# Running-maximum attention pooling interleaved with the second layer norm, and a reordered gate softmax

A Trainium2 kernel in raw Bass, reviewed for correctness before it was run.

## The reference

~~~python
import numpy as np
import jax
import jax.numpy as jnp
def _softmax(x, axis=-1):
    return jax.nn.softmax(x, axis=axis)
def _gelu(x):
    return jax.nn.gelu(x, approximate=True)
def _silu(x):
    return jax.nn.silu(x)
def _sigmoid(x):
    return jax.nn.sigmoid(x)
def _layernorm(x, axis=-1, eps=1e-05):
    m = jnp.mean(x, axis=axis, keepdims=True)
    v = jnp.var(x, axis=axis, keepdims=True)
    return (x - m) / jnp.sqrt(v + eps)
def _scatter_add(tgt, idx, src, axis=0):
    return tgt.at[idx].add(src)
def _segment_sum(src, seg, n):
    return jax.ops.segment_sum(src, seg, n)
kernel_name = 'mk_gps_d1_gnn_r8_112815'
def setup_inputs(seed: int=0):
    np.random.seed(seed)
    _w = jnp.asarray
    def _rec_inputs():
        import jax
        import jax.numpy as jnp
        _gk = jax.random.key(seed)
        x = -0.0002117 + 1 * jax.random.normal(jax.random.fold_in(_gk, 1), (1250, 512), jnp.float32)
        _s = jax.random.randint(jax.random.fold_in(_gk, 2), (10000,), 0, 1250, jnp.int32)
        _d = jax.random.randint(jax.random.fold_in(_gk, 3), (10000,), 0, 1250, jnp.int32)
        _loop = jnp.arange(1250, dtype=jnp.int32)
        src = jnp.concatenate([_s, _d, _loop])
        dst = jnp.concatenate([_d, _s, _loop])
        _o = jnp.argsort(dst, stable=True)
        src = src[_o]
        dst = dst[_o]
        edge_weight = jax.random.uniform(jax.random.fold_in(_gk, 12), (21250,), jnp.float32, 0.0, 0.999999)
        return (x, src, dst, edge_weight)
    x, src, dst, edge_weight = _rec_inputs()
    def _L0_gnn_setup():
        import jax, jax.numpy as jnp
        import numpy as np
        N_NODES = 6250
        N_EDGES = 200000
        IN_F = 512
        OUT_F = 512
        key = jax.random.key(seed)
        k1, k2, k3, k4, k5 = jax.random.split(key, 5)
        input = jax.random.normal(k1, (N_NODES, IN_F), dtype=jnp.float32)
        edge_index = jax.random.randint(k2, (2, N_EDGES), 0, N_NODES, dtype=jnp.int64)
        edge_vals = jax.random.uniform(k3, (N_EDGES,), dtype=jnp.float32)
        stdv = 1.0 / np.sqrt(OUT_F)
        weight = jax.random.uniform(k4, (IN_F, OUT_F), dtype=jnp.float32, minval=-stdv, maxval=stdv)
        bias = jax.random.uniform(k5, (OUT_F,), dtype=jnp.float32, minval=-stdv, maxval=stdv)
        return {'input': input, 'edge_index': edge_index, 'edge_vals': edge_vals, 'weight': weight, 'bias': bias}
    _L0_gnn_all = _L0_gnn_setup()
    _L0_gnn_in = {k: v for k, v in _L0_gnn_all.items() if k in ('weight', 'bias')}
    del _L0_gnn_all
    def _L0_mix_setup():
        import jax, jax.numpy as jnp
        import numpy as np
        DIM = 512
        HEADS = 8
        DIM_HEAD = 64
        SLICE = 32
        INNER = HEADS * DIM_HEAD
        key = jax.random.key(seed)
        ks = jax.random.split(key, 8)
        B, N = (8, 1024)
        s = 0.02
        return {'x': jax.random.normal(ks[0], (B, N, DIM), dtype=jnp.float32), 'W_in': jax.random.normal(ks[1], (DIM, INNER), dtype=jnp.float32) * s, 'b_in': jnp.zeros((INNER,), dtype=jnp.float32), 'Wq': jax.random.normal(ks[2], (DIM_HEAD, SLICE), dtype=jnp.float32) * s, 'Wk': jax.random.normal(ks[3], (DIM_HEAD, SLICE), dtype=jnp.float32) * s, 'Wv': jax.random.normal(ks[4], (DIM_HEAD, DIM_HEAD), dtype=jnp.float32) * s, 'W_out': jax.random.normal(ks[5], (INNER, DIM), dtype=jnp.float32) * s, 'b_out': jnp.zeros((DIM,), dtype=jnp.float32)}
    _L0_mix_all = _L0_mix_setup()
    _L0_mix_in = {k: v for k, v in _L0_mix_all.items() if k in ('W_in', 'b_in', 'Wq', 'Wk', 'Wv', 'W_out', 'b_out')}
    del _L0_mix_all
    def _L0_ffn_setup():
        import jax, jax.numpy as jnp
        import numpy as np
        B, S, D = (32, 512, 512)
        E, H, O, K = (8, 256, 512, 2)
        key = jax.random.key(seed)
        ks = jax.random.split(key, 5)
        sc = lambda k, shape, scale: jax.random.normal(k, shape, jnp.float32) * scale
        return {'x': sc(ks[0], (B, S, D), 1.0), 'attn_w': sc(ks[1], (D, 1), 0.05), 'attn_b': jnp.zeros((1,), jnp.float32), 'gate_w': sc(ks[2], (D, E), 0.05), 'gate_b': jnp.zeros((E,), jnp.float32), 'w1': sc(ks[3], (E, D, H), 0.02), 'b1': jnp.zeros((E, H), jnp.float32), 'w2': sc(ks[4], (E, H, O), 0.02), 'b2': jnp.zeros((E, O), jnp.float32)}
    _L0_ffn_all = _L0_ffn_setup()
    _L0_ffn_in = {k: v for k, v in _L0_ffn_all.items() if k in ('attn_w', 'attn_b', 'gate_w', 'gate_b', 'w1', 'b1', 'w2', 'b2')}
    del _L0_ffn_all
    return {'x': x, 'src': src, 'dst': dst, 'edge_weight': edge_weight, 'L0_gnn_weight': _L0_gnn_in['weight'], 'L0_gnn_bias': _L0_gnn_in['bias'], 'L0_mix_W_in': _L0_mix_in['W_in'], 'L0_mix_b_in': _L0_mix_in['b_in'], 'L0_mix_Wq': _L0_mix_in['Wq'], 'L0_mix_Wk': _L0_mix_in['Wk'], 'L0_mix_Wv': _L0_mix_in['Wv'], 'L0_mix_W_out': _L0_mix_in['W_out'], 'L0_mix_b_out': _L0_mix_in['b_out'], 'L0_ffn_attn_w': _L0_ffn_in['attn_w'], 'L0_ffn_attn_b': _L0_ffn_in['attn_b'], 'L0_ffn_gate_w': _L0_ffn_in['gate_w'], 'L0_ffn_gate_b': _L0_ffn_in['gate_b'], 'L0_ffn_w1': _L0_ffn_in['w1'], 'L0_ffn_b1': _L0_ffn_in['b1'], 'L0_ffn_w2': _L0_ffn_in['w2'], 'L0_ffn_b2': _L0_ffn_in['b2']}
def reference(x, src, dst, edge_weight, L0_gnn_weight, L0_gnn_bias, L0_mix_W_in, L0_mix_b_in, L0_mix_Wq, L0_mix_Wk, L0_mix_Wv, L0_mix_W_out, L0_mix_b_out, L0_ffn_attn_w, L0_ffn_attn_b, L0_ffn_gate_w, L0_ffn_gate_b, L0_ffn_w1, L0_ffn_b1, L0_ffn_w2, L0_ffn_b2):
    import jax
    import jax.numpy as jnp
    def _L0_gnn_ref(input, edge_index, edge_vals, weight, bias):
        import jax, jax.numpy as jnp
        import numpy as np
        N_NODES = 6250
        N_EDGES = 200000
        IN_F = 512
        OUT_F = 512
        support = jnp.matmul(input, weight)
        dst, src = (edge_index[0], edge_index[1])
        messages = support[src] * edge_vals[:, None]
        output = jax.ops.segment_sum(messages, dst, num_segments=input.shape[0])
        return output + bias
    def _L0_mix_ref(x, W_in, b_in, Wq, Wk, Wv, W_out, b_out):
        import jax, jax.numpy as jnp
        import numpy as np
        DIM = 512
        HEADS = 8
        DIM_HEAD = 64
        SLICE = 32
        INNER = HEADS * DIM_HEAD
        B, N, C = x.shape
        x_mid = (x @ W_in + b_in).reshape(B, N, HEADS, DIM_HEAD).transpose(0, 2, 1, 3)
        q = x_mid @ Wq
        k = x_mid @ Wk
        v = x_mid @ Wv
        q = jax.nn.softmax(q, axis=-1)
        k = jax.nn.softmax(k, axis=-2)
        kv = jnp.einsum('bhns,bhnc->bhsc', k, v)
        qkv = jnp.einsum('bhns,bhsc->bhnc', q, kv)
        qkv = qkv.transpose(0, 2, 1, 3).reshape(B, N, INNER)
        return qkv @ W_out + b_out
    def _L0_ffn_ref(x, attn_w, attn_b, gate_w, gate_b, w1, b1, w2, b2):
        import jax, jax.numpy as jnp
        import numpy as np
        B, S, D = (32, 512, 512)
        E, H, O, K = (8, 256, 512, 2)
        scores = x @ attn_w + attn_b
        aw = jax.nn.softmax(scores, axis=1)
        pooled = jnp.sum(x * aw, axis=1)
        gates = jax.nn.softmax(pooled @ gate_w + gate_b, axis=-1)
        _, idx = jax.lax.top_k(gates, K)
        mask = jnp.sum(jax.nn.one_hot(idx, E, dtype=gates.dtype), axis=-2)
        g = gates * mask
        g = g / (jnp.sum(g, axis=-1, keepdims=True) + 1e-09)
        h = jax.nn.gelu(jnp.einsum('bsd,edh->ebsh', x, w1) + b1[:, None, None, :], approximate=False)
        eo = jax.nn.gelu(jnp.einsum('ebsh,eho->ebso', h, w2) + b2[:, None, None, :], approximate=False)
        return jnp.einsum('ebso,be->bso', eo, g)
    edge_index = jnp.stack([src, dst])
    xn = _layernorm(x, axis=-1)
    x = x + _L0_gnn_ref(xn, edge_index, edge_weight, L0_gnn_weight, L0_gnn_bias) + _L0_mix_ref(xn[None], L0_mix_W_in, L0_mix_b_in, L0_mix_Wq, L0_mix_Wk, L0_mix_Wv, L0_mix_W_out, L0_mix_b_out)[0]
    x = x + _L0_ffn_ref(_layernorm(x, axis=-1)[None], L0_ffn_attn_w, L0_ffn_attn_b, L0_ffn_gate_w, L0_ffn_gate_b, L0_ffn_w1, L0_ffn_b1, L0_ffn_w2, L0_ffn_b2)[0]
    return x
_drawn_inputs = setup_inputs
def setup_inputs(seed=0):
    import zlib
    import numpy as np
    out = dict(_drawn_inputs(seed))
    spreads = {'L0_mix_b_in': (0.0, 0.344),
     'L0_mix_b_out': (0.0, 0.1),
     'L0_ffn_gate_b': (0.0, 0.8),
     'L0_ffn_b1': (0.0, 0.8),
     'L0_ffn_b2': (0.0, 0.372)}
    factors = {'L0_gnn_bias': 3.875,
     'L0_mix_W_in': 8.0,
     'L0_mix_Wq': 8.0,
     'L0_mix_Wk': 8.0,
     'L0_mix_Wv': 3.404,
     'L0_mix_W_out': 3.378,
     'L0_ffn_w1': 3.306,
     'L0_ffn_w2': 3.092}
    for name, (base, spread) in spreads.items():
        noise = np.random.default_rng([zlib.crc32(name.encode()), seed]).standard_normal(out[name].shape)
        drawn = base * np.exp(spread * noise) if base else spread * noise
        out[name] = jnp.asarray(drawn.astype(out[name].dtype))
    for name, factor in factors.items():
        out[name] = (out[name] * factor).astype(out[name].dtype)
    return out
~~~

## The kernel before

This version passed the check below.

Parts that the change does not touch are left out, as marked.

~~~python
from contextlib import ExitStack
import numpy as np
import concourse.bass as bass
from concourse import mybir
ALU = mybir.AluOpType
ACT = mybir.ActivationFunctionType
AX = mybir.AxisListType
F32, F16, BF16 = mybir.dt.float32, mybir.dt.float16, mybir.dt.bfloat16
I32, U32 = mybir.dt.int32, mybir.dt.uint32
P = 128
EPS = 1e-5
FAR = -1e30
def build(nc, x, src, dst, edge_weight, gnn_w, gnn_b, w_in, b_in, wq, wk, wv, w_out, b_out,
          attn_w, attn_b, gate_w, gate_b, w1, b1, w2, b2, out):
    N, D = x.shape
    NE = src.shape[0]
    HD, SL = wq.shape
    NH = D // HD
    NX, _, H = w1.shape
    T = (N + P - 1) // P
    NP = T * P
    TAIL = N - (T - 1) * P
    C = D // P
    HC = H // P
    RB = 16
    SEG = P // RB
    SPAN = NP // SEG
    BY_SPAN = (1 << 21) // SPAN + 1
    NB = NP // RB
    WIN = 3
    WE = WIN * P
    NT = NB * WIN
    GB = 512 // SPAN
    NG = (NB + GB - 1) // GB
    EP = 125
    EC = NE // EP
    LOW = 8
    BH = NB // LOW
# ... lines 39 to 41 left out
    Q = 4
    RING = 3
    SLOTS = [2, 1, 1] * T + [3, 3, 4, 4, 3, 3]
    assert sum(SLOTS) * Q == NT
    adj = nc.dram_tensor("adjacency", (NP, NP), F32).ap()
    adj_blocks = adj.rearrange("(b r) (h l) -> b (r h) l", r=RB, h=SEG)
    ctx = ExitStack()
    with ctx:
        def sb(name, shape, dt=F32):
            return ctx.enter_context(nc.sbuf_tensor(name, shape, dt))
        def sem(name):
            return ctx.enter_context(nc.semaphore(name))
        bank = [ctx.enter_context(nc.psum_tensor(f"bank{i}", [P, 512], F32)) for i in range(8)]
# ... lines 55 to 108 left out
        mid_t = sb("mid_t", [P, C, P])
        def carve(space, at, rows, dims, dt=F32):
            n = int(np.prod(dims))
            words = n if dt in (F32, I32) else (n + 1) // 2
# ... lines 113 to 120 left out
        AT = adj_space[:].rearrange("p (t n) -> p t n", t=T)
# ... lines 122 to 129 left out
        src_w, at = carve(adj_space, at, NB, [WE], I32)
        t_i, at = carve(adj_space, at, NB, [4, WE], I32)
        key_w, at = carve(adj_space, at, NB, [WE])
        assert at <= T * NP
        x2_space = sb("x2_space", [P, C * NP])
        x2_t = x2_space[:].rearrange("p (c n) -> p c n", c=C)
        k_sb, at = carve(x2_space, 0, P, [T, D // 2])
        b_out_b = x2_space[:, at:at + D]
        kxn, at = carve(x2_space, at, P, [2, D])
        kxn_t, at = carve(x2_space, at, P, [C, 2, P])
        place_w, at = carve(x2_space, at, NB, [WE])
        assert at <= C * NP
        hot_space = sb("hot_space", [P, (RING * (3 * P + SPAN) + 2 * P) * Q // 2])
        hot_row, at = carve(hot_space, 0, P, [RING, 3, P, Q], BF16)
        hot_col, at = carve(hot_space, at, P, [RING, SPAN, Q], BF16)
        hot_key, at = carve(hot_space, at, P, [2, P, Q], BF16)
        wgt_r = stage[:].rearrange("p a b n -> p (a b n)")[:, 0:NT]
        junk, at = carve(hot_space, 0, P, [D])
        x_t_space = sb("x_t_space", [P, 2 * C * P])
        x_t, _ = carve(x_t_space, 0, P, [2, C, P])
        k_diag, at = carve(x_t_space, 0, P, [2, P])
        k_max, at = carve(x_t_space, at, P, [D // 2])
        z_sb, _ = carve(x_t_space, 0, P, [2, D])
        s = {}
        def S(name):
            if name not in s:
                s[name] = sem(name)
            return s[name]
        XT, SUP, QK, QT = [[(k, t) for t in range(T)] for k in ("x_t", "support", "qk", "q_t")]
        uses = [
            ["count", "edges"] + [("adj", g) for g in range(0, NG, 2)]
            + [("expert", i) for i in range(0, 2 * T, 4)],
            ["start", "weights"] + ["covered"] + [("adj", g) for g in range(1, NG, 2)]
            + [("expert", i) for i in range(1, 2 * T, 4)],
            ["two_vt", ("w_in_t", 0), ("w_in_t", 2), "b_qk_row"] + XT + ["k_max_t"]
            + [("x2_t", m) for m in range(0, T, 2)] + ["score_max"] + [("expert", i) for i in range(2, 2 * T, 4)],
            [("w_in_t", 1), ("w_in_t", 3), "b_qk"] + QT + ["k_max_b"]
# ... lines 167 to 178 left out
        drained = [sem(f"drained{b}") for b in range(8)]
        def pt(use):
            return bank[turn[use][0]]
        def wait_free(eng, use):
            b, n = turn[use]
            if n:
                eng.wait_ge(drained[b], n)
        def wait_filled(eng, use):
            b, n = turn[use]
            eng.wait_ge(filled[b], n + 1)
        def wait_drained(eng, use):
            b, n = turn[use]
            eng.wait_ge(drained[b], n + 1)
        def groups_ended(before, after):
            ends = [min((g + 1) * GB, NB) * WIN for g in range(NG)]
            return [g for g in range(NG) if before < ends[g] <= after]
        def slot_tiles(k):
            return Q * sum(SLOTS[:k]), Q * sum(SLOTS[:k + 1])
        g_idx = [sb(f"g_idx{i}", [1, 8], U32) for i in range(1)][0]
        scores = sb("scores", [P, T])
        aw_b = sb("aw_b", [P, D])
        ab_b = sb("ab_b", [P, 1])
        tiny = sb("tiny", [P, 64])
        gw_sb = sb("gw_sb", [P, C, NX])
        gb_row = sb("gb_row", [1, NX])
        pooled = sb("pooled", [P, C])
        gate_b2 = sb("gate_b2", [P, 2])
        hid = AT[:, 0:4, :]
        e_w1 = AT[:, 4:6, 0:C * H].rearrange("p e (c h) -> p e c h", c=C)
        e_w2 = AT[:, 6:8, 0:HC * D].rearrange("p e (c n) -> p e c n", c=HC)
        e_b2 = AT[:, 8, 0:2 * D].rearrange("p (e n) -> p e n", e=2)
        e_b1 = tiny[:, 32:32 + 2 * HC].rearrange("p (e c) -> p e c", e=2)
        pre = support[:, 0:4, :]
        post = support[:, 4:8, :]
        rep_iota = stage[:, 0, 0, 0:P]
        rep_row = stage[:, 0, 1, 0:P]
        rep_col = stage[:, 0, 2, :]
        rep_acc = stage[:, 1, 0, :]
        rep_key, at = carve(hot_space, 0, EP, [EC])
        rep_place, at = carve(hot_space, at, EP, [EC])
        block = ctx.enter_context(nc.Block())
        @block.sync
        def _(sp):
            as_list = lambda a: a.rearrange("(p c) -> p c", p=EP)
            sp.dma_start(dst_all[:], as_list(dst)).then_inc(S("dst_in"), 16)
            sp.wait_ge(S("x_pad"), 1)
# ... lines 225 to 235 left out
            sp.dma_start(aw_b[:], attn_w.rearrange("d o -> (d o)").partition_broadcast(P)).then_inc(S("gate_in"), 16)
            sp.dma_start(ab_b[:], attn_b.partition_broadcast(P)).then_inc(S("gate_in"), 16)
            sp.dma_start(gw_sb[:], gate_w.rearrange("(c p) e -> p c e", p=P)).then_inc(S("gate_in"), 16)
            sp.dma_start(gb_row[:], gate_b.rearrange("(o e) -> o e", o=1)).then_inc(S("gate_in"), 16)
            for g in range(NG):
                nb = min(GB, NB - g * GB)
# ... lines 242 to 256 left out
            for k in range(T):
                sp.dma_start(AT[:, k, :], adj[P * k:P * (k + 1), :]).then_inc(S(f"adj_in{k}"), 16)
            sp.wait_ge(S("chosen"), 1)
            wait_filled(sp, ("out", T - 1))
            for e in range(2):
# ... lines 262 to 275 left out
        @block.gpsimd
        def _(pool):
            pool.memset(x_sb[:, T - 1, :], 0.0).then_inc(S("x_pad"), 1)
            pool.iota(iota_i[:], [[1, SPAN]], base=0, channel_multiplier=0).then_inc(S("iota_i"), 1)
            pool.iota(part_i[:], [[0, 1]], base=0, channel_multiplier=1).then_inc(S("iota_i"), 1)
            pool.memset(two_qk[:], 0.0).then_inc(S("two_zero"), 1)
            pool.memset(two_v[:], 0.0).then_inc(S("two_zero"), 1)
            pool.memset(ident[:], 0.0).then_inc(S("const0"), 1)
            pool.memset(is_high[:], 0.0).then_inc(S("const0"), 1)
            pool.memset(above_high[:], 1.0).then_inc(S("const0"), 1)
            pool.memset(tail_far[:], 0.0).then_inc(S("const0"), 1)
            pool.wait_ge(S("const0"), 4)
            pool.affine_select(out=ident[:], in_=ident[:], compare_op=ALU.not_equal, fill=1.0, base=0,
                               pattern=[[-1, P]], channel_multiplier=1).then_inc(S("ident"), 1)
            pool.affine_select(out=is_high[:], in_=is_high[:], compare_op=ALU.not_equal, fill=1.0, base=0,
                               pattern=[[1, BH], [0, LOW]], channel_multiplier=-1).then_inc(S("digits"), 1)
            pool.affine_select(out=above_high[:], in_=above_high[:], compare_op=ALU.is_gt, fill=0.0, base=0,
                               pattern=[[1, BH], [0, LOW]], channel_multiplier=-1).then_inc(S("digits"), 1)
            pool.affine_select(out=tail_far[:], in_=tail_far[:], compare_op=ALU.is_ge, fill=FAR, base=TAIL - 1,
                               pattern=[[0, 1]], channel_multiplier=-1).then_inc(S("const"), 1)
            pool.memset(ones[:], 1.0).then_inc(S("const"), 1)
            pool.memset(mid_t[:], 0.0).then_inc(S("const"), 1)
            pool.wait_ge(S("starts"), 1)
# ... lines 299 to 302 left out
            pool.wait_ge(S("b_sum_in"), 32)
            pool.tensor_tensor(b_sum[:], b_sum[:], b_out_b, ALU.add).then_inc(S("b_sum"), 1)
            pool.wait_ge(S("b_sum"), 1)
            pool.wait_ge(S("normed"), T)
            for t in range(T):
                pool.tensor_tensor(x_sb[:, t, :], x_sb[:, t, :], b_sum[:], ALU.add).then_inc(S("x_biased"), 1)
        @block.tensor
        def _(pe):
            mm = nc.tensor.matmul
            def end(ins, use):
                ins.then_inc(filled[turn[use][0]], 1)
            pe.wait_ge(S("list_hot"), 2)
# ... lines 315 to 448 left out
            with pe.If(missing != 0):
                with pe.Fori(0, NB * EC) as n:
                    pe.wait_ge(S("rep_hot"), n + 1)
                    mm(bank[0][:, 0:SPAN], rep_row[:], rep_col[:], start=True, stop=True).then_inc(S("rep_done"), 1)
            with pe.Else():
                pe.nop()
# ... lines 455 to 478 left out
            for h in range(2):
# ... lines 480 to 483 left out
                end(last, ("z", h))
            def turn_x2(m):
                wait_free(pe, ("x2_t", m))
                pe.wait_ge(S("normed2"), m + 1)
# ... lines 488 to 491 left out
            for m in range(T + 2):
                if m < T:
                    wait_free(pe, ("out", m))
                    for k in range(T):
                        if m == 0:
                            pe.wait_ge(S(f"adj_in{k}"), 16)
                            wait_drained(pe, ("support", k))
                        mm(pt(("out", m))[:], AT[:, k, P * m:P * m + P], support[:, k, :], start=(k == 0), stop=False)
                    if m == 0:
                        wait_drained(pe, ("q_t", T - 1))
                    for h in range(2):
                        if m == 0:
                            wait_drained(pe, ("z", h))
                        last = mm(pt(("out", m))[:], q_t[:, h, P * m:P * m + P], z_sb[:, h, :],
                                  start=False, stop=(h == 1))
                    end(last, ("out", m))
                if m >= 2:
                    turn_x2(m - 2)
            wait_free(pe, "score_max")
            pe.wait_ge(S("score_top"), 1)
            end(nc.tensor.transpose(pt("score_max")[0:1, 0:P], tiny[:, 0:1], ident[:]), "score_max")
            wait_drained(pe, "score_max")
            wait_free(pe, "score_b")
            end(mm(pt("score_b")[:, 0:1], ones[0:1, :], tiny[0:1, 1:2], start=True, stop=True), "score_b")
            pe.wait_ge(S("score_exp"), 1)
            wait_free(pe, "pooled")
            for c in range(C):
                for t in range(T):
                    mm(pt("pooled")[:, c:c + 1], xn[:, t, P * c:P * c + P], scores[:, t:t + 1],
                       start=(t == 0), stop=(t == T - 1))
            end(mm(pt("pooled")[:, 8:9], ones[:], tiny[:, 3:4], start=True, stop=True), "pooled")
            wait_drained(pe, "pooled")
            wait_free(pe, "gates")
            for c in range(C):
                last = mm(pt("gates")[0:1, 0:NX], pooled[:, c:c + 1], gw_sb[:, c, :], start=(c == 0), stop=(c == C - 1))
            end(last, "gates")
            pe.wait_ge(S("shares"), 1)
            wait_free(pe, "gates_b")
            end(mm(pt("gates_b")[:, 0:2], ones[0:1, :], tiny[0:1, 24:26], start=True, stop=True), "gates_b")
            for i in range(12):
                e, half, chunk = i // 6, i // 3 % 2, i % 3
                n0, n1 = 512 * chunk, min(512 * (chunk + 1), NP)
                wait_free(pe, ("hid", i))
                if i % 6 == 0:
                    pe.wait_ge(S(f"w1_in{e}"), 16)
                    for m in (T - 1, T - 2):
                        wait_drained(pe, ("x2_t", m))
                for c in range(C):
                    last = mm(pt(("hid", i))[:, 0:n1 - n0], e_w1[:, e, c, half:H:HC], x2_t[:, c, n0:n1],
# ... lines 541 to 546 left out
                    if m == 0:
                        pe.wait_ge(S(f"w2_in{e}"), 16)
                        for i in range(6 * e, 6 * e + 6):
                            wait_drained(pe, ("hid", i))
                    for c in range(HC):
                        last = mm(pt(use)[:], hid[:, 2 * e + c, P * m:P * m + P], e_w2[:, e, c, :],
                                  start=(c == 0), stop=(c == HC - 1))
                    end(last, use)
        @block.scalar
        def _(act):
            cp = nc.scalar.copy
            def drain(use, out_ap, in_ap):
                wait_filled(act, use)
                cp(out_ap, in_ap).then_inc(drained[turn[use][0]], 1)
            def drain_x2(m):
                wait_filled(act, ("x2_t", m))
                cp(x2_t[:, :, P * m:P * m + P], pt(("x2_t", m))[:].rearrange("p (c n) -> p c n", c=C)
                   ).then_inc(drained[turn[("x2_t", m)][0]], 1)
            act.dma_start(w_in_sb[:], w_in.rearrange("(c p) n -> p c n", p=P)).then_inc(S("w_in_in"), 16)
            act.wait_ge(S("two_zero"), 2)
            for i in range(2):
                act.dma_start(two_qk[HD * i:HD * i + HD, 0, i, :], wq).then_inc(S("two_in"), 16)
                act.dma_start(two_qk[HD * i:HD * i + HD, 1, i, :], wk).then_inc(S("two_in"), 16)
                act.dma_start(two_v[HD * i:HD * i + HD, HD * i:HD * i + HD], wv).then_inc(S("two_in"), 16)
            act.dma_start(w_out_sb[:], w_out.rearrange("(c p) n -> p c n", p=P)).then_inc(S("w_out_in"), 16)
            act.dma_start(b_in_col[:], b_in.rearrange("(c p) -> p c", p=P),
                          allow_slow_non_contiguous=True).then_inc(S("b_in_in"), 16)
            drain("two_vt", two_vt[:], pt("two_vt")[:, 0:P])
            for p in range(C):
                drain(("w_in_t", p), w_in_t[:, p, :], pt(("w_in_t", p))[:])
            act.wait_ge(S("variances"), 1)
            act.wait_ge(S("eps"), 1)
            nc.scalar.activation(spread[:], moments[:, :, 1], ACT.Sqrt, bias=eps[:]).then_inc(S("spread"), 1)
            for p in range(C):
                drain(("w_vo", p), w_vo[:, p, :], pt(("w_vo", p))[:])
            for m in range(C):
                drain(("w_qk", m), w_qk[:, m, :], pt(("w_qk", m))[:])
            drain("b_qk_row", b_qk_row[:], pt("b_qk_row")[0:1, :])
            drain("b_qk", b_qk[:], pt("b_qk")[:])
            def groups(k):
                for g in groups_ended(*slot_tiles(k)):
                    nb = min(GB, NB - g * GB)
                    if g >= 2:
                        act.wait_ge(S(f"adj_out{g % 2}"), 16 * (g // 2))
                    drain(("adj", g), stage[:, g % 2, 0:nb, :].rearrange("p b l -> p (b l)"),
                          pt(("adj", g))[:, 0:nb * SPAN])
            for t in range(T + 2):
                if t < T:
                    if t >= 2:
                        wait_filled(act, ("qk", t - 2))
                    drain(("x_t", t), x_t[:, t % 2].rearrange("p c n -> p (c n)"), pt(("x_t", t))[:])
                    groups(3 * t)
# ... lines 599 to 601 left out
                if 1 <= t <= T:
                    act.wait_ge(S("q_less"), t)
                    nc.scalar.activation(q_buf[:, (t - 1) % 4, :], q_buf[:, (t - 1) % 4, :], ACT.Exp
                                         ).then_inc(S("q_exp"), 1)
                if t >= 2:
                    wait_filled(act, ("q_t", t - 2))
                    cp(q_t[:, :, P * (t - 2):P * (t - 1)],
                       pt(("q_t", t - 2))[:, 0:2 * P].rearrange("p (h n) -> p h n", h=2)
                       ).then_inc(drained[turn[("q_t", t - 2)][0]], 1)
            groups(3 * T)
            groups(3 * T + 1)
            act.wait_ge(S("k_less"), 1)
            nc.scalar.activation(k_sb[:], k_sb[:], ACT.Exp).then_inc(S("k_exp"), 1)
            for k in range(3 * T + 2, len(SLOTS)):
                groups(k)
            for i in range(2):
                drain(("kxn_t", i), kxn_t[:, 2 * i:2 * i + 2].rearrange("p c h n -> p (c h n)"), pt(("kxn_t", i))[:])
            for h in range(2):
                drain(("z", h), z_sb[:, h, :], pt(("z", h))[:])
            for m in range(T):
                act.wait_ge(S("moments2"), m + 1)
                nc.scalar.activation(spread[:, m:m + 1], moments[:, m, 1:2], ACT.Sqrt, bias=eps[:]
                                     ).then_inc(S("spread2"), 1)
                if m >= 2:
                    drain_x2(m - 2)
            drain_x2(T - 2)
            drain_x2(T - 1)
            act.wait_ge(S("score_far"), 1)
            nc.scalar.activation(scores[:], scores[:], ACT.Exp, bias=tiny[:, 2:3], accum_out=tiny[:, 3:4]
                                 ).then_inc(S("score_exp"), 1)
            act.wait_ge(S("gate_less"), 1)
            nc.scalar.activation(tiny[0:1, 8:8 + NX], tiny[0:1, 8:8 + NX], ACT.Exp, accum_out=tiny[0:1, 5:6]
                                 ).then_inc(S("gate_exp"), 1)
            for i in range(12):
                e, half, chunk = i // 6, i // 3 % 2, i % 3
                n0, n1 = 512 * chunk, min(512 * (chunk + 1), NP)
                wait_filled(act, ("hid", i))
                if i % 6 == 0:
                    act.wait_ge(S(f"b1_in{e}"), 16)
                nc.scalar.activation(hid[:, 2 * e + half, n0:n1], pt(("hid", i))[:, 0:n1 - n0], ACT.Gelu,
                                     bias=e_b1[:, e, half:half + 1]).then_inc(drained[turn[("hid", i)][0]], 1)
            for i in range(2 * T):
                act.wait_ge(S("pre"), i + 1)
                if i >= 4:
                    act.wait_ge(S("y_ready"), (i - 4) // 2 + 1)
                nc.scalar.activation(post[:, i % 4, :], pre[:, i % 4, :], ACT.Gelu).then_inc(S("post"), 1)
        @block.vector
        def _(v):
            link_count = [0]
            def link(ins):
                link_count[0] += 1
                ins.then_inc(S("v_link"), 1)
# ... lines 654 to 674 left out
            link(ts(base_f[:], part_f[:], float(P), None, ALU.mult))
            def moments_of(t):
                link(nc.vector.bn_stats(stats[:, t, :], x_sb[:, t, :]))
                return nc.vector.bn_aggr(moments[:, t, :], stats[:, t, :])
# ... lines 679 to 681 left out
            wait_filled(v, "count")
            nc.vector.tensor_copy(count_sb[:], pt("count")[0:BH, 0:LOW + 1]).then_inc(drained[0], 1)
            wait_filled(v, "start")
            link(tt(start_parts[:], pt("start")[0:NB, 0:LOW], low_mask[0:NB, :], ALU.mult))
            link(tr(start_f[:, 0:1], start_parts[:], AX.X, ALU.add))
            tt(start_f[:, 1:2], start_f[:, 0:1], pt("start")[0:NB, 16:17], ALU.add).then_inc(drained[1], 1)
            wait_drained(v, "start")
            ts(start_u[:], start_f[:, 1:2], float(NE - WE), None, ALU.min).then_inc(S("starts"), 1)
            for t in range(2, T):
                if t % 3 == 0 and t < T - 1:
# ... lines 692 to 709 left out
            link(tt(t_i[:, 2, :], t_i[:, 0, :], t_i[:, 1, :], ALU.bitwise_or))
            ts(key_w[:], t_i[:, 2, :], base_f[0:NB, :], None, ALU.subtract).then_inc(S("window_keys"), 1)
            nc.vector.scalar_tensor_tensor(out=place_w[:], in0=t_i[:, 1, :], scalar=float(-SPAN), in1=src_w[:],
                                           op0=ALU.mult, op1=ALU.add).then_inc(S("window_keys"), 1)
            link(ts(t_i[:, 0, :], dst_w[:], 4, None, ALU.logical_shift_right))
            link(ts(t_i[:, 1, :], t_i[:, 0, :], part_f[0:NB, :], None, ALU.is_equal))
            tr(covered[:], t_i[:, 1, :], AX.X, ALU.add).then_inc(S("window_keys"), 1)
            wait_filled(v, "edges")
            by_tile = lambda a: a.rearrange("p (c b) -> p c b", c=WIN)
            to_tile = lambda a: a.rearrange("p (b c) -> p c b", c=WIN)
            link(nc.vector.tensor_copy(to_tile(key_h[:]), by_tile(pt("edges")[:, 0:NT])))
            nc.vector.tensor_copy(to_tile(place_h[:]), by_tile(pt("edges")[:, NT:2 * NT])).then_inc(drained[0], 1)
            wait_drained(v, "edges")
            wait_filled(v, "weights")
            wgt = by_tile(pt("weights")[:, 0:NT])
            rest = by_tile(wgt_r)
            link(nc.vector.tensor_copy(to_tile(wgt_b[:, 0, :]), wgt))
            tt(rest, wgt, to_tile(wgt_b[:, 0, :]), ALU.subtract).then_inc(drained[1], 1)
            wait_drained(v, "weights")
            link(nc.vector.tensor_copy(to_tile(wgt_b[:, 1, :]), rest))
            link(tt(to_tile(wgt_b[:, 2, :]), rest, to_tile(wgt_b[:, 1, :]), ALU.subtract))
            wait_filled(v, "covered")
            link(ts(tiny[0:1, 60:61], pt("covered")[0:1, 0:1], -1.0, float(NE), ALU.mult, ALU.add))
            nc.vector.tensor_copy(missing_i[:], tiny[0:1, 60:61]).then_inc(drained[1], 1)
            wait_drained(v, "covered")
            v.sem_inc(S("missing_known"), 1)
            def edge_tiles(a, b):
                for lot in range(a // Q, b // Q):
                    slot, tiles = lot % RING, slice(Q * lot, Q * (lot + 1))
# ... lines 739 to 750 left out
                    tt(hot_row[:, slot], hot_key[:, lot % 2].unsqueeze(1).to_broadcast([P, 3, P, Q]),
                       wgt_b[:, :, tiles].unsqueeze(2).to_broadcast([P, 3, P, Q]), ALU.mult
                       ).then_inc(S("hot_ready"), 1)
            def softmax_q(t):
                wait_filled(v, ("qk", t))
                if t == 0:
# ... lines 757 to 760 left out
                tt(k_sb[:, t, :], pt(("qk", t))[:, D // 2:D], b_qk[:, D // 2:D], ALU.add
                   ).then_inc(drained[turn[("qk", t)][0]], 1)
                q = q_buf[:, t % 4, :].rearrange("p (h s) -> p h s", h=NH)
                link(tr(q_red[:, t, 0, :], q, AX.X, ALU.max))
                tt(q, q, q_red[:, t, 0, :].unsqueeze(2).to_broadcast([P, NH, SL]), ALU.subtract
                   ).then_inc(S("q_less"), 1)
            def share_q(t):
                v.wait_ge(S("q_exp"), t + 1)
                q = q_buf[:, t % 4, :].rearrange("p (h s) -> p h s", h=NH)
# ... lines 770 to 784 left out
            link(ts(k_sb[:, T - 1, :], k_sb[:, T - 1, :], tail_far[:], None, ALU.add))
            tr(k_max[:], k_sb[:].rearrange("p t n -> p n t"), AX.X, ALU.max).then_inc(S("k_max"), 1)
            edge_tiles(*slot_tiles(3 * T))
            wait_filled(v, "k_max_t")
            tr(k_max_t[:], pt("k_max_t")[:, 0:2 * P].rearrange("p (h n) -> p h n", h=2), AX.X, ALU.max
               ).then_inc(drained[turn["k_max_t"][0]], 1)
            wait_drained(v, "k_max_t")
            for h in range(2):
                ts(k_diag[:, h, :], ident[:], k_max_t[:, h:h + 1], None, ALU.mult).then_inc(S("k_diag"), 1)
            edge_tiles(*slot_tiles(3 * T + 1))
            wait_filled(v, "k_max_b")
            tt(k_sb[:], k_sb[:], pt("k_max_b")[:, 0:2 * P].unsqueeze(1).to_broadcast([P, T, 2 * P]), ALU.subtract
               ).then_inc(drained[turn["k_max_b"][0]], 1)
            wait_drained(v, "k_max_b")
            v.sem_inc(S("k_less"), 1)
# ... lines 800 to 806 left out
            with v.If(missing != 0):
                for half in range(2):
                    v.wait_ge(S(f"adj_out{half}"), 16 * ((NG + 1 - half) // 2))
                ts(hi_i[:], dst_all[:], 3, None, ALU.logical_shift_left).then_inc(S("rep_v"), 1)
                ts(lo_i[:], src_all[:], float(BY_SPAN), None, ALU.mult).then_inc(S("rep_v"), 1)
                v.wait_ge(S("rep_v"), 2)
                ts(lo_i[:], lo_i[:], 21, None, ALU.logical_shift_right).then_inc(S("rep_v"), 1)
                v.wait_ge(S("rep_v"), 3)
                tt(hi_i[:], hi_i[:], lo_i[:], ALU.bitwise_or).then_inc(S("rep_v"), 1)
                v.wait_ge(S("rep_v"), 4)
                nc.vector.tensor_copy(rep_key, hi_i[:]).then_inc(S("rep_v"), 1)
                nc.vector.scalar_tensor_tensor(out=rep_place, in0=lo_i[:], scalar=float(-SPAN), in1=src_all[:],
                                               op0=ALU.mult, op1=ALU.add).then_inc(S("rep_v"), 1)
                ts(rep_iota, iota_i[:, 0:P], float(-P), None, ALU.add).then_inc(S("rep_v"), 1)
                v.wait_ge(S("rep_v"), 7)
                with v.Fori(0, NB) as b:
                    nc.vector.memset(rep_acc, 0.0).then_inc(S("rep_zero"), 1)
                    v.wait_ge(S("rep_zero"), b + 1)
                    ts(rep_iota, rep_iota, float(P), None, ALU.add).then_inc(S("rep_moved"), 1)
                    with v.Fori(0, EC) as c:
                        v.wait_ge(S("rep_moved"), b + 1)
                        ts(rep_row[0:EP, :], rep_iota[0:EP, :], rep_key[:, bass.ds(c, 1)], None, ALU.is_equal)
                        ts(rep_col[0:EP, :], iota_i[0:EP, :], rep_place[:, bass.ds(c, 1)],
                           w_all[:, bass.ds(c, 1)], ALU.is_equal, ALU.mult).then_inc(S("rep_hot"), 1)
                        v.wait_ge(S("rep_done"), b * EC + c + 1)
                        tt(rep_acc, rep_acc, bank[0][:, 0:SPAN], ALU.add).then_inc(S("rep_added"), 1)
                        v.wait_ge(S("rep_added"), b * EC + c + 1)
                        v.nop()
# ... lines 835 to 839 left out
            wait_filled(v, "k_sum")
            nc.vector.reciprocal(k_inv[:], pt("k_sum")[:, 0:2]).then_inc(drained[turn["k_sum"][0]], 1)
            wait_drained(v, "k_sum")
            v.wait_ge(S("b_sum"), 1)
            for h in range(2):
                wait_filled(v, ("kxn", h))
                ts(kxn[:, h, :], pt(("kxn", h))[:], k_inv[:, h:h + 1], None, ALU.mult
                   ).then_inc(drained[turn[("kxn", h)][0]], 1)
            wait_filled(v, "mid_t")
            v.wait_ge(S("b_in_in"), 16)
            for p in range(C):
                for i in range(2):
                    rows = slice(HD * i, HD * i + HD)
                    col = 2 * SL * (p % 2) + SL * i
                    last = ts(mid_t[rows, p, col:col + SL], pt("mid_t")[rows, P * p + col:P * p + col + SL],
                              b_in_col[rows, p:p + 1], None, ALU.add)
                    if (p, i) == (C - 1, 1):
                        last.then_inc(drained[turn["mid_t"][0]], 1)
                    else:
                        link(last)
            v.wait_ge(S("x_biased"), T)
            v.wait_ge(S("gate_in"), 64)
            for m in range(T + 1):
                if m < T:
                    wait_filled(v, ("out", m))
                    tt(x_sb[:, m, :], x_sb[:, m, :], pt(("out", m))[:], ALU.add
                       ).then_inc(drained[turn[("out", m)][0]], 1)
                    wait_drained(v, ("out", m))
                    moments_of(m).then_inc(S("moments2"), 1)
                if m >= 1:
                    t = m - 1
                    v.wait_ge(S("spread2"), t + 1)
                    v.wait_ge(S("moments2"), t + 1)
                    link(nc.vector.reciprocal(rstd[:, t:t + 1], spread[:, t:t + 1]))
                    ts(xn[:, t, :], x_sb[:, t, :], moments[:, t, 0:1], rstd[:, t:t + 1], ALU.subtract, ALU.mult
                       ).then_inc(S("normed2"), 1)
                    v.wait_ge(S("normed2"), t + 1)
                    link(nc.vector.tensor_tensor_reduce(out=junk[:], in0=xn[:, t, :], in1=aw_b[:], scale=1.0, scalar=0.0,
                                                        op0=ALU.mult, op1=ALU.add, accum_out=scores[:, t:t + 1]))
            link(ts(scores[:], scores[:], ab_b[:], None, ALU.add))
            link(ts(scores[:, T - 1:T], scores[:, T - 1:T], tail_far[:], None, ALU.add))
            tr(tiny[:, 0:1], scores[:], AX.X, ALU.max).then_inc(S("score_top"), 1)
            wait_filled(v, "score_max")
            tr(tiny[0:1, 1:2], pt("score_max")[0:1, 0:P], AX.X, ALU.max).then_inc(drained[turn["score_max"][0]], 1)
            wait_filled(v, "score_b")
            ts(tiny[:, 2:3], pt("score_b")[:, 0:1], -1.0, None, ALU.mult).then_inc(drained[turn["score_b"][0]], 1)
            wait_drained(v, "score_b")
            v.sem_inc(S("score_far"), 1)
            wait_filled(v, "pooled")
            link(nc.vector.reciprocal(tiny[:, 4:5], pt("pooled")[:, 8:9]))
            ts(pooled[:], pt("pooled")[:, 0:C], tiny[:, 4:5], None, ALU.mult).then_inc(drained[turn["pooled"][0]], 1)
            wait_filled(v, "gates")
            tt(tiny[0:1, 8:8 + NX], pt("gates")[0:1, 0:NX], gb_row[:], ALU.add).then_inc(drained[turn["gates"][0]], 1)
            wait_drained(v, "gates")
            link(tr(tiny[0:1, 6:7], tiny[0:1, 8:8 + NX], AX.X, ALU.max))
            ts(tiny[0:1, 8:8 + NX], tiny[0:1, 8:8 + NX], tiny[0:1, 6:7], None, ALU.subtract).then_inc(S("gate_less"), 1)
            v.wait_ge(S("gate_exp"), 1)
            link(nc.vector.reciprocal(tiny[0:1, 7:8], tiny[0:1, 5:6]))
            link(ts(tiny[0:1, 8:8 + NX], tiny[0:1, 8:8 + NX], tiny[0:1, 7:8], None, ALU.mult))
            link(nc.vector.max(tiny[0:1, 16:24], tiny[0:1, 8:8 + NX]))
            nc.vector.max_index(g_idx[:], tiny[0:1, 16:24], tiny[0:1, 8:8 + NX]).then_inc(S("chosen"), 1)
            link(tt(tiny[0:1, 26:27], tiny[0:1, 16:17], tiny[0:1, 17:18], ALU.add))
            link(ts(tiny[0:1, 26:27], tiny[0:1, 26:27], 1e-9, None, ALU.add))
            link(nc.vector.reciprocal(tiny[0:1, 27:28], tiny[0:1, 26:27]))
            ts(tiny[0:1, 24:26], tiny[0:1, 16:18], tiny[0:1, 27:28], None, ALU.mult).then_inc(S("shares"), 1)
            wait_filled(v, "gates_b")
            nc.vector.tensor_copy(gate_b2[:], pt("gates_b")[:, 0:2]).then_inc(drained[turn["gates_b"][0]], 1)
            wait_drained(v, "gates_b")
            def combine(m):
                v.wait_ge(S("post"), 2 * m + 2)
                link(nc.vector.scalar_tensor_tensor(out=x_sb[:, m, :], in0=post[:, 2 * m % 4, :], scalar=gate_b2[:, 0:1],
                                                    in1=x_sb[:, m, :], op0=ALU.mult, op1=ALU.add))
                nc.vector.scalar_tensor_tensor(out=x_sb[:, m, :], in0=post[:, (2 * m + 1) % 4, :],
                                               scalar=gate_b2[:, 1:2], in1=x_sb[:, m, :], op0=ALU.mult,
                                               op1=ALU.add).then_inc(S("y_ready"), 1)
            for m in range(T):
                for e in range(2):
                    i = 2 * m + e
                    wait_filled(v, ("expert", i))
                    if m == 0:
# ... lines 920 to 922 left out
                    tt(pre[:, i % 4, :], pt(("expert", i))[:], e_b2[:, e, :], ALU.add
                       ).then_inc(drained[turn[("expert", i)][0]], 1)
                    wait_drained(v, ("expert", i))
                    v.sem_inc(S("pre"), 1)
# ... lines 927 to 929 left out
_INS = ["x", "src", "dst", "edge_weight", "L0_gnn_weight", "L0_gnn_bias", "L0_mix_W_in", "L0_mix_b_in", "L0_mix_Wq",
        "L0_mix_Wk", "L0_mix_Wv", "L0_mix_W_out", "L0_mix_b_out", "L0_ffn_attn_w", "L0_ffn_attn_b", "L0_ffn_gate_w",
        "L0_ffn_gate_b", "L0_ffn_w1", "L0_ffn_b1", "L0_ffn_w2", "L0_ffn_b2"]
def kernel(**inputs):
# ... lines 934 to 937 left out
    for name in _INS:
        a = np.ascontiguousarray(inputs[name])
        arrays[f"in_{name}"] = a
        args.append(nc.dram_tensor(f"in_{name}", a.shape, mybir.dt.from_np(a.dtype), kind="ExternalInput").ap())
    shape = tuple(inputs["x"].shape)
    args.append(nc.dram_tensor("out_y", shape, F32, kind="ExternalOutput").ap())
# ... lines 944 to 947 left out
~~~

## The change

The pooling softmax over nodes moves off the tail of the second layer norm. Each partition keeps a running maximum in `neg`, a running weighted sum in `pool_acc` and a running weight total in `pool_sum`, updated as each tile of `xn` is normalised. At the end only a per-partition rescale by `pool_share` and a few one-column matmuls remain. The gate takes its top two from the raw logits, so the expert weight loads can start before the gate's exponentials.

~~~diff
--- before.py
+++ after.py
@@ -144,8 +144,10 @@
         hot_col, at = carve(hot_space, at, P, [RING, SPAN, Q], BF16)
         hot_key, at = carve(hot_space, at, P, [2, P, Q], BF16)
         wgt_r = stage[:].rearrange("p a b n -> p (a b n)")[:, 0:NT]
         junk, at = carve(hot_space, 0, P, [D])
+        pool_acc, at = carve(hot_space, at, P, [D])
+        pool_add, at = carve(hot_space, at, P, [2, D])
         x_t_space = sb("x_t_space", [P, 2 * C * P])
         x_t, _ = carve(x_t_space, 0, P, [2, C, P])
         k_diag, at = carve(x_t_space, 0, P, [2, P])
         k_max, at = carve(x_t_space, at, P, [D // 2])
@@ -202,8 +204,12 @@
         gw_sb = sb("gw_sb", [P, C, NX])
         gb_row = sb("gb_row", [1, NX])
         pooled = sb("pooled", [P, C])
         gate_b2 = sb("gate_b2", [P, 2])
+        neg = sb("neg", [P, 2 * T + 1])
+        fade = sb("fade", [P, T, 2])
+        pool_sum = sb("pool_sum", [P, 1])
+        pool_share = sb("pool_share", [P, 1])
         hid = AT[:, 0:4, :]
         e_w1 = AT[:, 4:6, 0:C * H].rearrange("p e (c h) -> p e c h", c=C)
         e_w2 = AT[:, 6:8, 0:HC * D].rearrange("p e (c n) -> p e c n", c=HC)
         e_b2 = AT[:, 8, 0:2 * D].rearrange("p (e n) -> p e n", e=2)
@@ -507,20 +513,19 @@
                     end(last, ("out", m))
                 if m >= 2:
                     turn_x2(m - 2)
             wait_free(pe, "score_max")
-            pe.wait_ge(S("score_top"), 1)
-            end(nc.tensor.transpose(pt("score_max")[0:1, 0:P], tiny[:, 0:1], ident[:]), "score_max")
+            pe.wait_ge(S("score_top"), T)
+            end(nc.tensor.transpose(pt("score_max")[0:1, 0:P], neg[:, 2 * T:2 * T + 1], ident[:]), "score_max")
             wait_drained(pe, "score_max")
             wait_free(pe, "score_b")
             end(mm(pt("score_b")[:, 0:1], ones[0:1, :], tiny[0:1, 1:2], start=True, stop=True), "score_b")
-            pe.wait_ge(S("score_exp"), 1)
+            pe.wait_ge(S("pool_share"), 1)
+            pe.wait_ge(S("pool_added"), 2 * T - 2)
             wait_free(pe, "pooled")
             for c in range(C):
-                for t in range(T):
-                    mm(pt("pooled")[:, c:c + 1], xn[:, t, P * c:P * c + P], scores[:, t:t + 1],
-                       start=(t == 0), stop=(t == T - 1))
-            end(mm(pt("pooled")[:, 8:9], ones[:], tiny[:, 3:4], start=True, stop=True), "pooled")
+                mm(pt("pooled")[:, c:c + 1], pool_acc[:, P * c:P * c + P], pool_share[:], start=True, stop=True)
+            end(mm(pt("pooled")[0:1, 8:9], pool_share[:], pool_sum[:], start=True, stop=True), "pooled")
             wait_drained(pe, "pooled")
             wait_free(pe, "gates")
             for c in range(C):
                 last = mm(pt("gates")[0:1, 0:NX], pooled[:, c:c + 1], gw_sb[:, c, :], start=(c == 0), stop=(c == C - 1))
@@ -561,8 +566,19 @@
             def drain_x2(m):
                 wait_filled(act, ("x2_t", m))
                 cp(x2_t[:, :, P * m:P * m + P], pt(("x2_t", m))[:].rearrange("p (c n) -> p c n", c=C)
                    ).then_inc(drained[turn[("x2_t", m)][0]], 1)
+            def pool_tile(t):
+                if t == 0:
+                    return
+                act.wait_ge(S("score_top"), t + 1)
+                nc.scalar.activation(fade[:, t, :], neg[:, 2 * t:2 * t + 2], ACT.Exp, bias=neg[:, 2 * t + 2:2 * t + 3],
+                                     scale=-1.0).then_inc(S("fade"), 1)
+                act.wait_ge(S("fade"), t)
+                if t >= 3:
+                    act.wait_ge(S("pool_added"), 2 * (t - 2))
+                nc.scalar.activation(pool_add[:, t % 2, :], xn[:, t, :], ACT.Identity, scale=fade[:, t, 1:2]
+                                     ).then_inc(S("pool_add"), 1)
             act.dma_start(w_in_sb[:], w_in.rearrange("(c p) n -> p c n", p=P)).then_inc(S("w_in_in"), 16)
             act.wait_ge(S("two_zero"), 2)
             for i in range(2):
                 act.dma_start(two_qk[HD * i:HD * i + HD, 0, i, :], wq).then_inc(S("two_in"), 16)
@@ -623,16 +639,20 @@
                 nc.scalar.activation(spread[:, m:m + 1], moments[:, m, 1:2], ACT.Sqrt, bias=eps[:]
                                      ).then_inc(S("spread2"), 1)
                 if m >= 2:
                     drain_x2(m - 2)
+                    pool_tile(m - 2)
+            pool_tile(T - 2)
             drain_x2(T - 2)
+            pool_tile(T - 1)
+            act.wait_ge(S("score_far"), 1)
+            nc.scalar.activation(pool_share[:], neg[:, 2 * T:2 * T + 1], ACT.Exp, bias=tiny[:, 2:3], scale=-1.0
+                                 ).then_inc(S("pool_share"), 1)
             drain_x2(T - 1)
-            act.wait_ge(S("score_far"), 1)
-            nc.scalar.activation(scores[:], scores[:], ACT.Exp, bias=tiny[:, 2:3], accum_out=tiny[:, 3:4]
-                                 ).then_inc(S("score_exp"), 1)
             act.wait_ge(S("gate_less"), 1)
             nc.scalar.activation(tiny[0:1, 8:8 + NX], tiny[0:1, 8:8 + NX], ACT.Exp, accum_out=tiny[0:1, 5:6]
                                  ).then_inc(S("gate_exp"), 1)
+            nc.scalar.activation(tiny[0:1, 16:18], tiny[0:1, 16:18], ACT.Exp).then_inc(S("gate_exp"), 1)
             for i in range(12):
                 e, half, chunk = i // 6, i // 3 % 2, i % 3
                 n0, n1 = 512 * chunk, min(512 * (chunk + 1), NP)
                 wait_filled(act, ("hid", i))
@@ -856,8 +876,21 @@
                     if (p, i) == (C - 1, 1):
                         last.then_inc(drained[turn["mid_t"][0]], 1)
                     else:
                         link(last)
+            def pool_update(t):
+                v.wait_ge(S("pool_add"), t)
+                if t == 1:
+                    before, total = xn[:, 0, :], ones[:, 0:1]
+                else:
+                    before, total = pool_acc, pool_sum[:]
+                    v.wait_ge(S("pool_added"), 2 * (t - 1))
+                nc.vector.scalar_tensor_tensor(out=pool_acc, in0=before, scalar=fade[:, t, 0:1],
+                                               in1=pool_add[:, t % 2, :], op0=ALU.mult, op1=ALU.add
+                                               ).then_inc(S("pool_added"), 1)
+                nc.vector.scalar_tensor_tensor(out=pool_sum[:], in0=total, scalar=fade[:, t, 0:1],
+                                               in1=fade[:, t, 1:2], op0=ALU.mult, op1=ALU.add
+                                               ).then_inc(S("pool_added"), 1)
             v.wait_ge(S("x_biased"), T)
             v.wait_ge(S("gate_in"), 64)
             for m in range(T + 1):
                 if m < T:
@@ -875,30 +908,42 @@
                        ).then_inc(S("normed2"), 1)
                     v.wait_ge(S("normed2"), t + 1)
                     link(nc.vector.tensor_tensor_reduce(out=junk[:], in0=xn[:, t, :], in1=aw_b[:], scale=1.0, scalar=0.0,
                                                         op0=ALU.mult, op1=ALU.add, accum_out=scores[:, t:t + 1]))
-            link(ts(scores[:], scores[:], ab_b[:], None, ALU.add))
-            link(ts(scores[:, T - 1:T], scores[:, T - 1:T], tail_far[:], None, ALU.add))
-            tr(tiny[:, 0:1], scores[:], AX.X, ALU.max).then_inc(S("score_top"), 1)
+                    link(ts(neg[:, 2 * t + 1:2 * t + 2], scores[:, t:t + 1], ab_b[:], -1.0, ALU.add, ALU.mult))
+                    if t == T - 1:
+                        link(ts(neg[:, 2 * t + 1:2 * t + 2], neg[:, 2 * t + 1:2 * t + 2], tail_far[:], None,
+                                ALU.subtract))
+                    before = 2 * t if t else 1
+                    tt(neg[:, 2 * t + 2:2 * t + 3], neg[:, before:before + 1], neg[:, 2 * t + 1:2 * t + 2], ALU.min
+                       ).then_inc(S("score_top"), 1)
+                    v.wait_ge(S("score_top"), t + 1)
+                    if t >= 2:
+                        pool_update(t - 1)
             wait_filled(v, "score_max")
-            tr(tiny[0:1, 1:2], pt("score_max")[0:1, 0:P], AX.X, ALU.max).then_inc(drained[turn["score_max"][0]], 1)
+            tr(tiny[0:1, 1:2], pt("score_max")[0:1, 0:P], AX.X, ALU.min).then_inc(drained[turn["score_max"][0]], 1)
+            pool_update(T - 1)
             wait_filled(v, "score_b")
-            ts(tiny[:, 2:3], pt("score_b")[:, 0:1], -1.0, None, ALU.mult).then_inc(drained[turn["score_b"][0]], 1)
+            nc.vector.tensor_copy(tiny[:, 2:3], pt("score_b")[:, 0:1]).then_inc(drained[turn["score_b"][0]], 1)
             wait_drained(v, "score_b")
             v.sem_inc(S("score_far"), 1)
             wait_filled(v, "pooled")
-            link(nc.vector.reciprocal(tiny[:, 4:5], pt("pooled")[:, 8:9]))
-            ts(pooled[:], pt("pooled")[:, 0:C], tiny[:, 4:5], None, ALU.mult).then_inc(drained[turn["pooled"][0]], 1)
+            nc.vector.tensor_copy(pooled[:], pt("pooled")[:, 0:C]).then_inc(S("pooled"), 1)
+            nc.vector.reciprocal(tiny[0:1, 4:5], pt("pooled")[0:1, 8:9]).then_inc(drained[turn["pooled"][0]], 1)
+            wait_drained(v, "pooled")
             wait_filled(v, "gates")
-            tt(tiny[0:1, 8:8 + NX], pt("gates")[0:1, 0:NX], gb_row[:], ALU.add).then_inc(drained[turn["gates"][0]], 1)
+            nc.vector.scalar_tensor_tensor(out=tiny[0:1, 8:8 + NX], in0=pt("gates")[0:1, 0:NX], scalar=tiny[0:1, 4:5],
+                                           in1=gb_row[:], op0=ALU.mult, op1=ALU.add
+                                           ).then_inc(drained[turn["gates"][0]], 1)
             wait_drained(v, "gates")
-            link(tr(tiny[0:1, 6:7], tiny[0:1, 8:8 + NX], AX.X, ALU.max))
-            ts(tiny[0:1, 8:8 + NX], tiny[0:1, 8:8 + NX], tiny[0:1, 6:7], None, ALU.subtract).then_inc(S("gate_less"), 1)
-            v.wait_ge(S("gate_exp"), 1)
-            link(nc.vector.reciprocal(tiny[0:1, 7:8], tiny[0:1, 5:6]))
-            link(ts(tiny[0:1, 8:8 + NX], tiny[0:1, 8:8 + NX], tiny[0:1, 7:8], None, ALU.mult))
             link(nc.vector.max(tiny[0:1, 16:24], tiny[0:1, 8:8 + NX]))
             nc.vector.max_index(g_idx[:], tiny[0:1, 16:24], tiny[0:1, 8:8 + NX]).then_inc(S("chosen"), 1)
+            link(nc.vector.tensor_copy(tiny[0:1, 6:7], tiny[0:1, 16:17]))
+            v.wait_ge(S("chosen"), 1)
+            ts(tiny[0:1, 8:24], tiny[0:1, 8:24], tiny[0:1, 6:7], None, ALU.subtract).then_inc(S("gate_less"), 1)
+            v.wait_ge(S("gate_exp"), 2)
+            link(nc.vector.reciprocal(tiny[0:1, 7:8], tiny[0:1, 5:6]))
+            link(ts(tiny[0:1, 16:18], tiny[0:1, 16:18], tiny[0:1, 7:8], None, ALU.mult))
             link(tt(tiny[0:1, 26:27], tiny[0:1, 16:17], tiny[0:1, 17:18], ALU.add))
             link(ts(tiny[0:1, 26:27], tiny[0:1, 26:27], 1e-9, None, ALU.add))
             link(nc.vector.reciprocal(tiny[0:1, 27:28], tiny[0:1, 26:27]))
             ts(tiny[0:1, 24:26], tiny[0:1, 16:18], tiny[0:1, 27:28], None, ALU.mult).then_inc(S("shares"), 1)
~~~

## The check

The check is the build for the chip, then a run in the instruction-level simulator with its race detector on. The run must end, and the outputs must be finite and agree with the reference within bounds. The ways it can end:

A. it passes
B. a data race: two accesses to the same memory (SBUF, PSUM or DRAM) that nothing orders, a PSUM bank conflict among them
C. a semaphore race: a wait that different increments can meet, or an increment or clear that is not ordered with a wait and can change what the wait sees
D. deadlock or hang: instructions wait on each other for ever, whether the build finds the cycle, the simulator stops, or the run times out
E. NaN or inf turns up in an output or on the way
F. wrong values: finite, but they differ from the reference by more than the check allows
G. a read of memory that was never written or still holds another tile's data, or an access out of bounds
H. the build refuses the kernel: no space, an operand or instruction that the hardware rules do not allow, or a check of the builder such as low-precision accumulation
I. the chip stops the program with an error

## The review, before the run

Sizes: T = 10, D = 512, C = 4, NX = 8.

**Scratch space.** `hot_space` has (3·544 + 256)·2 = 3776 words. `junk`, `pool_acc` and `pool_add` end at word 2048, inside old `hot_row`. ACT drained every adjacency group before writing `pool_add`, and DVE has waited on `out`. Safe.

**Running softmax.** `neg[:, 2t+1]` is the negated score and `neg[:, 2t+2]` the running minimum. The last column is 20 of 21.
- `fade[:, t, 0]` is exp(old max − new max) and `fade[:, t, 1]` is exp(score − new max).
- Tile 0 has weight 1, so starting from `xn[:, 0, :]` and `ones` is right. `neg[:, 0]` and `fade[:, 0]` are never read.
- Padding rows become +1e30 in `neg`, giving weight 0 and fade 1. No NaN.

**Counts.** `pool_update` runs for t = 1..9, with two increments each, so 18 = `2 * T - 2`.
- `pool_add` reaches 9. The reuse wait `2 * (t - 2)` covers the two-slot ring.
- `score_top` reaches 10, `gate_exp` reaches 2, and `fade` matches t.

**Loop order.** DVE trip m waits for `pool_add` ≥ m−2. ACT supplies it in its trip m, after `spread2` and `drain_x2(m-2)`, which need only `moments2` m+1 and `normed2` m−1. After the loop, `pool_tile(8)` needs `score_top` 9 and `pool_tile(9)` needs 10. No cycle in these.

**Gate.** The top two of the logits equal the top two of the softmax. `tiny[8:24]` is fully written by then, and `max_index` is waited for through `chosen` before the in-place subtract. `1/total` is applied before the bias. Values are right.

**PSUM `pooled`.** Every column is a one-matmul group. The PSUM page of the Trainium skill says a starting matmul clears written-bits, not data, so earlier columns survive.

**`pooled` in SBUF.** Its copy increments `S("pooled")`, which nobody waits on. PE relies on the later `reciprocal`, whose completion raises `drained`. This holds if DVE completes in order, but it is a modest race risk.

**Smaller doubts.** `ones` is newly read by DVE, and its ordering rests on hidden `const` waits or later Pool increments. About 172 bytes per partition are added.

**Least trusted place: the ACT tail.** Previously both `drain_x2(T - 2)` and `drain_x2(T - 1)` preceded `act.wait_ge(S("score_far"), 1)`. Now `drain_x2(T - 1)` comes after that wait and after `pool_share`.
- `score_far` is raised by DVE only after `wait_filled(v, "score_b")`.
- PE fills `score_b` only after `wait_free(pe, "score_b")`, which requires every earlier use of that bank to be drained.

So the bank of `score_b` decides.
- Banks 0, 1 and 2 are shown in full and do not hold it. Bank 2 holds `k_max_t`, even `x2_t`, `score_max`, then experts.
- Bank 3's shown line ends with `QT + ["k_max_b"]`, and its continuation is not shown. Each shown bank takes two lines, and the gap fits that pattern.
- The natural mirror of bank 2 is odd `x2_t`, `score_b`, then experts, as `k_max_t` and `k_max_b` already pair across banks 2 and 3.

With that layout the use before `score_b` is `("x2_t", 9)`, whose drain is `drain_x2(T - 1)`. PE waits for that drain, ACT waits for `score_far` before performing it, and DVE waits for `score_b` before raising `score_far`. That is a closed three-engine cycle. `score_max` escapes, because `drain_x2(T - 2)` still comes before the wait. `pooled` would also escape in bank 3, because ACT reaches the drain after `pool_share`.

If `score_b` sits in banks 4–7 behind `out`, which DVE drains, the new order is harmless and the rest looks sound. The diff does not touch `uses`.

Chances: A 36%, B 7%, C 2%, D 46%, E 1%, F 2%, G 2%, H 4%, I 0%.

Forecast: D

## The result

The version deadlocked.

~~~text
DeadlockException: Deadlock detected!
simulate(): machine quiescent with 15 timeline(s) still parked — deadlock:
  core 0 I-165: parked on SemWait { wait: SyncWait { sync_type: semaphore, id: 141, ant_name: Some("chosen"), wait_mode: sem_ge_imm, wait_value: Some(1), wait_reg: None }, receive_overhead_ns: 0 }
  core 0 I-2090: parked on DeviceAcquire { device: Engine { engine: PE, component: WAIT_STAGE }, role: OTHER, parts: DeviceParts { mask: 65535, mode: 0 } }
  core 0 I-2090: parked on SemWait { wait: SyncWait { sync_type: semaphore, id: 111, ant_name: Some("drained3"), wait_mode: sem_ge_imm, wait_value: Some(19), wait_reg: None }, receive_overhead_ns: 29 }
  core 0 I-2093: parked on DeviceAcquire { device: Engine { engine: PE, component: WAIT_STAGE }, role: OTHER, parts: DeviceParts { mask: 65535, mode: 0 } }
  core 0 I-2552: parked on SemWait { wait: SyncWait { sync_type: semaphore, id: 192, ant_name: Some("score_far"), wait_mode: sem_ge_imm, wait_value: Some(1), wait_reg: None }, receive_overhead_ns: 8 }
  core 0 I-2554: parked on DeviceAcquire { device: Engine { engine: Activation, component: WAIT_STAGE }, role: OTHER, parts: DeviceParts { mask: 65535, mode: 0 } }
  core 0 I-2556: parked on DeviceAcquire { device: Engine { engine: Activation, component: WAIT_STAGE }, role: OTHER, parts: DeviceParts { mask: 65535, mode: 0 } }
  core 0 I-2557: parked on DeviceAcquire { device: Engine { engine: Activation, component: WAIT_STAGE }, role: OTHER, parts: DeviceParts { mask: 65535, mode: 0 } }
  core 0 I-2559: parked on DeviceAcquire { device: Engine { engine: Activation, component: WAIT_STAGE }, role: OTHER, parts: DeviceParts { mask: 65535, mode: 0 } }
  core 0 I-3546: parked on SemWait { wait: SyncWait { sync_type: semaphore, id: 103, ant_name: Some("filled3"), wait_mode: sem_ge_imm, wait_value: Some(20), wait_reg: None }, receive_overhead_ns: 7 }
  core 0 I-3548: parked on DeviceAcquire { device: Engine { engine: DVE, component: WAIT_STAGE }, role: OTHER, parts: DeviceParts { mask: 65535, mode: 0 } }
  core 0 I-3730: parked on SemWait { wait: SyncWait { sync_type: semaphore, id: 96, ant_name: Some("barrier_Pool_Activation_PE_DVE_SP_gather"), wait_mode: sem_ge_imm, wait_value: Some(4), wait_reg: None }, receive_overhead_ns: 8 }
  Core 0: PE waits for ACT, ACT waits for DVE, DVE waits for PE.
  The program has branches, so an instruction said to be still to come may never run.
[cut]
~~~

## The repair

A later version passed the same check. Against the failing version:

~~~diff
--- before.py
+++ after.py
@@ -637,23 +637,23 @@
             for m in range(T):
                 act.wait_ge(S("moments2"), m + 1)
                 nc.scalar.activation(spread[:, m:m + 1], moments[:, m, 1:2], ACT.Sqrt, bias=eps[:]
                                      ).then_inc(S("spread2"), 1)
                 if m >= 2:
                     drain_x2(m - 2)
                     pool_tile(m - 2)
             pool_tile(T - 2)
             drain_x2(T - 2)
+            drain_x2(T - 1)
             pool_tile(T - 1)
             act.wait_ge(S("score_far"), 1)
             nc.scalar.activation(pool_share[:], neg[:, 2 * T:2 * T + 1], ACT.Exp, bias=tiny[:, 2:3], scale=-1.0
                                  ).then_inc(S("pool_share"), 1)
-            drain_x2(T - 1)
             act.wait_ge(S("gate_less"), 1)
             nc.scalar.activation(tiny[0:1, 8:8 + NX], tiny[0:1, 8:8 + NX], ACT.Exp, accum_out=tiny[0:1, 5:6]
                                  ).then_inc(S("gate_exp"), 1)
             nc.scalar.activation(tiny[0:1, 16:18], tiny[0:1, 16:18], ACT.Exp).then_inc(S("gate_exp"), 1)
             for i in range(12):
                 e, half, chunk = i // 6, i // 3 % 2, i % 3
                 n0, n1 = 512 * chunk, min(512 * (chunk + 1), NP)
                 wait_filled(act, ("hid", i))
                 if i % 6 == 0:
~~~

## Which parts matter

Each of these was run through the same check:

- only the part of the repair at lines 646 to 646 (from `pool_tile(T - 1)`) of the failing version: failed with a data race ("PsumBankConflict: PSUM bank conflict (core 0): DVE READ(bank3) and the earlier PE WRITE(bank3) both use PSUM bank 3, partitions 0-31, and nothing orders them: the earlier instruction is PE instruction #1391 and engine DVE is only synchronized with PE instructions through #1383. Two engines may not access one 2048-byte PSUM bank within the same 32-partition quadrant at the same time, reads included and whether or not their bytes overlap (here partitions 0-127 on PE and 0-127 on DVE): the bank is one single-ported RAM per partition and the hardware does no")
- only the part of the repair at lines 650 to 650 (from `drain_x2(T - 1)`) of the failing version: deadlocked, as before

## Why

The fault is the place of one drain in the ACT program. The failing version runs `pool_tile(T - 1)`, then `act.wait_ge(S("score_far"), 1)`, then the `pool_share` activation, and only then `drain_x2(T - 1)`. Before the change, both `drain_x2(T - 2)` and `drain_x2(T - 1)` stood before that wait.

`drain_x2(T - 1)` frees the bank that holds `("x2_t", T - 1)`. With T = 10 this is `("x2_t", 9)`. Three programs meet here.

- **PE**, in code order: `turn_x2(T - 1)` in the last trip of its loop, then the `score_max` transpose, then `wait_free(pe, "score_b")`, then the `score_b` matmul.
- **DVE**, in code order: the read of `score_max`, `pool_update(T - 1)`, `wait_filled(v, "score_b")`, the copy into `tiny[:, 2:3]`, and last `v.sem_inc(S("score_far"), 1)`.
- **ACT**, in code order: the `score_far` wait, then the drain.

PE stands at `wait_free` until ACT's later drain. ACT stands at `score_far` until DVE's later increment. DVE stands at `wait_filled` until PE's later matmul. The message says the same: "PE waits for ACT, ACT waits for DVE, DVE waits for PE."

The numbers fit. The visible part of bank 3's list is `("w_in_t", 1)`, `("w_in_t", 3)`, `"b_qk"`, ten of `QT` and `"k_max_b"`, which is 14 uses. Five odd `x2_t` uses bring it to 19, so `score_b` is use number 19 counted from 0. `wait_free` then waits for `drained3` at 19, and `wait_filled` for `filled3` at 20. These are the two printed waits on bank 3, beside `score_far` at 1. SP's wait on `chosen` is a consequence, since DVE never reaches `max_index`.

`score_max` escapes, because `drain_x2(T - 2)` still comes before the `score_far` wait.

The repair moves the drain to just after `drain_x2(T - 2)`. At that point it needs only the PE turn of tile 9. That turn needs `normed2` at 10, the earlier drains of its bank and the PE work before it, and none of these depends on `score_far`. The cycle is gone, so this is a cure and not a silenced check.

The part runs show that the insertion and the removal are one move.

- **Removal alone** leaves no drain of `("x2_t", 9)`, so `drained3` stays one short, and it deadlocked as before.
- **Insertion alone** opens the cycle but drains the tile twice. The second drain adds a surplus increment to `drained3`. A later `wait_free` on bank 3 can then pass one drain too early, letting PE write a bank that DVE has not finished reading. This fits the reported conflict between "DVE READ(bank3) and the earlier PE WRITE(bank3)".

The running-maximum arithmetic, the scratch space in `hot_space`, the `pool_added` and `score_top` counts and the reordered gate have nothing to do with the fault. The repaired version keeps them all and passed.

The tail of bank 3's list is left out above, so the odd `x2_t` uses are inferred. The counts and the success of moving exactly this drain support that. Which two uses collided in the insertion-only run is not settled.

## On a chip

The same program would hang on a chip, since the cycle consists of semaphore waits in three engines' in-order programs and does not depend on timing. This rests on the code and on the Trainium skill's page on debugging hangs, which names unsatisfiable semaphore waits as a cause of kernel hangs that end in an execution timeout.

## The review in hindsight

The review was right, and its forecast names the cycle that the tool reported. The deciding step was to compare the order on ACT before and after: "Now `drain_x2(T - 1)` comes after that wait and after `pool_share`." It then followed `score_far` back to `wait_filled(v, "score_b")` and on to `wait_free(pe, "score_b")`, which closed the loop through a bank instead of a named semaphore.

The bank of `score_b` stands in a line left out above. The review inferred it from the way `k_max_t` and `k_max_b` pair across banks 2 and 3, and said what would follow if the inference failed. The 36% left on A answers to that gap.

It also explained correctly why `score_max` escapes. Its smaller doubts, such as the `S("pooled")` increment that nothing waits on and the new DVE read of `ones`, raised nothing in the repaired version's run.

## What to carry to other kernels

When a change moves a PSUM drain past a semaphore wait, find the bank's next use and trace whether that wait's increment depends on it. Draw the chain through the bank's filled and drained counts as well as through the named semaphores, because the cycle here ran through `drained3` and `filled3`. Move a counted drain as a whole: leaving it out kept the deadlock, and doing it twice let PE and DVE meet in one bank.
